# A change to a kernel

A Trainium2 kernel in raw Bass for eight cores. Each change is traced through the code before it is run; then its result is given, and at the end why.

## The inputs

From the reference program:

~~~python
kernel_name = 'mk_prb_d1_jaxref_2048_5848e3'
def setup_inputs(seed: int = 0):
    np.random.seed(seed)
    _w = jnp.asarray
    def _L0_attn_setup():
        import jax, jax.numpy as jnp
        import numpy as np
        HIDDEN = 2048
        NUM_HEADS = 16
        HEAD_DIM = HIDDEN // NUM_HEADS
        SCALE = HEAD_DIM ** (-0.5)
        key = jax.random.key(seed)
        ks = jax.random.split(key, 5)
        B, S = (2, 2048)
        init = HIDDEN ** (-0.5)
        return {'hidden_states': jax.random.normal(ks[0], (B, S, HIDDEN), dtype=jnp.float32), 'Wq': jax.random.normal(ks[1], (HIDDEN, HIDDEN), dtype=jnp.float32) * init, 'Wk': jax.random.normal(ks[2], (HIDDEN, HIDDEN), dtype=jnp.float32) * init, 'Wv': jax.random.normal(ks[3], (HIDDEN, HIDDEN), dtype=jnp.float32) * init, 'Wo': jax.random.normal(ks[4], (HIDDEN, HIDDEN), dtype=jnp.float32) * init}
    _L0_attn_in = _L0_attn_setup()
    def _L0_ffn_setup():
        import jax, jax.numpy as jnp
        import numpy as np
        B_, S, D = (4, 4096, 2048)
        OUT = 2048
        E, R = (8, 16)
        ALPHA = 32.0
        SCALING = ALPHA / R
        key = jax.random.key(seed)
        ks = jax.random.split(key, 6)
        x = jax.random.normal(ks[0], (B_, S, D), dtype=jnp.float32)
        W_base = jax.random.normal(ks[1], (OUT, D), dtype=jnp.float32) * D ** (-0.5)
        b_base = jax.random.normal(ks[2], (OUT,), dtype=jnp.float32) * 0.01
        router_W = jax.random.normal(ks[3], (E, D), dtype=jnp.float32) * D ** (-0.5)
        A = jax.random.normal(ks[4], (E, R, D), dtype=jnp.float32) * D ** (-0.5)
        Bw = jax.random.normal(ks[5], (E, OUT, R), dtype=jnp.float32) * 0.02
        return {'x': x, 'W_base': W_base, 'b_base': b_base, 'router_W': router_W, 'A': A, 'Bw': Bw}
    _L0_ffn_in = _L0_ffn_setup()
    _d = {
        "L0_attn_hidden_states": _L0_attn_in["hidden_states"],
        "L0_attn_Wq": _L0_attn_in["Wq"],
        "L0_attn_Wk": _L0_attn_in["Wk"],
        "L0_attn_Wv": _L0_attn_in["Wv"],
        "L0_attn_Wo": _L0_attn_in["Wo"],
        "L0_ffn_W_base": _L0_ffn_in["W_base"],
        "L0_ffn_b_base": _L0_ffn_in["b_base"],
        "L0_ffn_router_W": _L0_ffn_in["router_W"],
        "L0_ffn_A": _L0_ffn_in["A"],
        "L0_ffn_Bw": _L0_ffn_in["Bw"],
    }
    _x0 = _d["L0_attn_hidden_states"]
    _d["L0_attn_hidden_states"] = jax.random.normal(jax.random.fold_in(jax.random.key(seed), 1), (4, 2048, 2048), dtype=_x0.dtype)
    del _x0
    return _d
~~~

## The kernel

This version passes the check below. Parts that the changes do not touch are left out, as marked.

~~~python
import numpy as np
import ml_dtypes
import concourse.bass as bass
import concourse.mybir as mybir
from contextlib import ExitStack
from concourse.bass_utils import run_bass_kernel_spmd
F32 = mybir.dt.float32
BF16 = mybir.dt.bfloat16
AF = mybir.ActivationFunctionType
ALU = mybir.AluOpType
AX = mybir.AxisListType
D = 2048
S = 2048
SO = 1024
H = 16
E = 8
R = 16
NC_ = 16
TW = 256
NX = S // TW
XT = NC_ * TW
NT = S // 128
ER = E * R
AW = ER + E
WC = NC_ * 128
SCALE = 128.0 ** -0.5
SHIFT = -24.0
EPS = 1e-5
LAG = 3
NP = 5
SPLIT = (0, 1, 2, 3)
BY_ROW = (5, 6, 7)
PRO = (("V", 0), ("V", 1), ("V", 2), ("V", 3), ("K", 0), ("Q", 0), ("V", 4), ("V", 5), ("V", 6), ("V", 7), ("K", 1),
       ("Q", 1), ("V", 8), ("V", 9), ("V", 10), ("V", 11), ("K", 2), ("V", 12), ("V", 13))
def pro_evicted(m):
    n = sum(kind == "V" for kind, _ in PRO[:m + 1])
    return n, m + 1 - n
def slot_units(h):
    if h == 0:
        return [("K", 0, 16), ("K", 1, 16), ("S", 7, 1), ("K", 2, 16), ("V0", 14, 16), ("V0", 15, 16), ("K0", 3, 16),
                ("Q", 0, 16), ("Q", 1, 16), ("K", 3, 16)] + [("V", i, 16) for i in range(4)]
    if h < 15:
        units = [("K", s, 16) for s in range(4)] + [("Q", s, 16) for s in range(2)]
        if h < 12:
            units += [("V", 4 * (h % 4) + i, 16) for i in range(4)]
        return units
    return [("A", t, 4) for t in range(8)] + [("B", 0, 16), ("T", 0, 2), ("B", 1, 16)]
def ticks_after(h, t):
    total = sum(u[2] for u in slot_units(h))
    steps = 15 if 12 <= h < 15 else 16
    return min(total, -(-total * (t + 1) // steps))
def units_ending(h, t):
    out, at = [], 0
    before = ticks_after(h, t - 1) if t > 0 else 0
    for i, u in enumerate(slot_units(h)):
        at += u[2]
        if before < at <= ticks_after(h, t):
            out.append(i)
    return out
UNITS_BEFORE = [sum(len([u for u in slot_units(k) if u[0] != "B"]) for k in range(h)) for h in range(16)]
def unit_done(h, kind, idx):
    return UNITS_BEFORE[h] + [u[:2] for u in slot_units(h)].index((kind, idx)) + 1
def kq_done(h):
    return unit_done(h, "K", 3) if h == 0 else unit_done(h, "Q", 1)
def means_before(i):
    return i + sum(k < i for k in SPLIT)
def turn(h, t):
    return 16 * h + t + max(h - 1, 0) + (1 if h >= 1 and t >= 2 else 0)
def sum_turn(h):
    return 16 * (h + 1) + 2 + h if h < 15 else turn(15, 15) + 1
def build():
    nc = bass.Bass("TRN2", target_bir_lowering=False)
    x_d = nc.dram_tensor("x", [NX, 128, XT], F32, kind="ExternalInput").ap()
    wq_d = nc.dram_tensor("wq", [H, 128, WC], F32, kind="ExternalInput").ap()
    wk_d = nc.dram_tensor("wk", [H, 128, WC], F32, kind="ExternalInput").ap()
    wv_d = nc.dram_tensor("wv", [4, 4, 128, WC], F32, kind="ExternalInput").ap()
    wo_d = nc.dram_tensor("wo", [NC_, 128, WC], F32, kind="ExternalInput").ap()
    wb_d = nc.dram_tensor("wb", [NC_, 128, WC], F32, kind="ExternalInput").ap()
    aw_d = nc.dram_tensor("aw", [128, NC_ * AW], F32, kind="ExternalInput").ap()
    bw_d = nc.dram_tensor("bw", [ER, D], F32, kind="ExternalInput").ap()
    bb_d = nc.dram_tensor("bb", [128, NC_], F32, kind="ExternalInput").ap()
    eye_d = nc.dram_tensor("eye", [128, 128], BF16, kind="ExternalInput").ap()
    xt_d = nc.dram_tensor("xt", [len(BY_ROW), 128, 2, D], F32, kind="ExternalInput").ap()
    y_d = nc.dram_tensor("y", [D, SO], F32, kind="ExternalOutput").ap()
    with ExitStack() as top:
        EC = top.enter_context
        def sb(name, shape, dt):
            return EC(nc.sbuf_tensor(name, shape, dt))
# ... lines 89 to 103 left out
        ones_s = sb("ones_s", [128, 128], BF16)
# ... lines 105 to 111 left out
        dm_s = sb("dm_s", [128, TW], BF16)
        dr_s = sb("dr_s", [128, TW], BF16)
# ... lines 114 to 122 left out
        mb_s = scr[:, 6 * TW:8 * TW]
        rb_s = scr[:, 8 * TW:16 * TW]
        xt_s = (attn_s[:, 12 * 1024:16 * 1024], attn_s[:, XT:2 * XT])
        stg_s = v_s[:, 0:NT * 512].bitcast(F32)
        P0 = EC(nc.psum_tensor("P0", [128, 1024], F32))
        P1 = EC(nc.psum_tensor("P1", [128, 1024], F32))
        PAV = EC(nc.psum_tensor("PAV", [128, 1024], F32))
        PPJ = EC(nc.psum_tensor("PPJ", [128, 1024], F32))
        PS = (P0, P1)
        def bank(b):
            return (P0, P1, PAV, PPJ)[b // 2][:, (b % 2) * 512:(b % 2 + 1) * 512]
        def pro_psum(m):
            return bank(4 + (m + 1) % 4)
        def sem(name):
            return EC(nc.semaphore(name))
        d_x = [sem(f"d_x{i}") for i in range(2 * NX)]
        d_xt = [sem(f"d_xt{i}") for i in range(len(BY_ROW))]
        d_wv = [sem(f"d_wv{i}") for i in range(4)]
        d_wk = [sem(f"d_wk{i}") for i in range(2)]
        d_wq = [sem(f"d_wq{i}") for i in range(2)]
        d_wo = [sem(f"d_wo{i}") for i in range(8)]
        d_xr = [sem(f"d_xr{i}") for i in range(4)]
        d_y = [sem(f"d_y{i}") for i in range(4)]
        d_aw, d_bw, d_bb, d_eye = (sem(n) for n in ("d_aw", "d_bw", "d_bb", "d_eye"))
        s_bn, s_mv, s_dm, s_dr, s_c2, a_lt, a_rt, a_ac, a_mv = (
            sem(n) for n in ("s_bn", "s_mv", "s_dm", "s_dr", "s_c2", "a_lt", "a_rt", "a_ac", "a_mv"))
        s_const, s_mp, s_mean, s_cen, s_sp, s_r, s_kq, s_xn, s_ev, s_rt, s_coll, s_norm, s_y = (
            sem(n) for n in ("s_const", "s_mp", "s_mean", "s_cen", "s_sp", "s_r", "s_kq", "s_xn", "s_ev", "s_rt",
                             "s_coll", "s_norm", "s_y"))
        a_warm, a_sq, a_ln, a_rstd, a_ev, a_turn, a_rec = (
            sem(n) for n in ("a_warm", "a_sq", "a_ln", "a_rstd", "a_ev", "a_turn", "a_rec"))
        t_m1, t_m2, t_s1, t_s2, t_r, t_pro, t_unit, t_sc, t_av, t_sum, t_base, t_y = (
            sem(n) for n in ("t_m1", "t_m2", "t_s1", "t_s2", "t_r", "t_pro", "t_unit", "t_sc", "t_av", "t_sum",
                             "t_base", "t_y"))
        xn4 = xn_s[:].rearrange("p (t c k) -> p t c k", c=NC_, k=TW)
        def xslice(c, s):
            if s < 2:
                return xn_s[:, 2 * s * XT:(2 * s + 2) * XT].rearrange("p (t c k) -> p t c k", c=NC_, k=128)[:, :, c, :]
            return xn4[:, 2 * s:2 * s + 2, c, :]
        def pair(buf, o, c):
            return buf[:, o:o + XT].rearrange("p (t c k) -> p t c k", c=NC_, k=128)[:, :, c, :]
        def xtok(c, t):
            if t // 2 in SPLIT:
                o = t * (XT // 2) + c * 128
                return xn_s[:, o:o + 128]
            o = (t // 2) * XT + c * TW + (t % 2) * 128
            return xn_s[:, o:o + 128]
        def two(ap, s=0):
            return ap.rearrange("p (a b) -> p a b", b=128 if s < 2 else TW)
        def wslot(i):
            return w_s[:, i * WC:(i + 1) * WC]
        def wk(h, c):
            return wslot(4 + 2 * (h % 2))[:, c * 128:(c + 1) * 128]
        def wq(h, c):
            return wslot(5 + 2 * (h % 2))[:, c * 128:(c + 1) * 128]
        def wv(c):
            return w_s[:, c * 512:(c + 1) * 512]
        def kbuf(h):
            return k_s[:, (h % 2) * S:(h % 2 + 1) * S]
        def qbuf(h):
            return q_s[:, (h % 2) * SO:(h % 2 + 1) * SO]
        def vbuf(g, t):
            o = ((g % 2) * NT + t) * 512
            return v_s[:, o:o + 512]
        def pbuf(i):
            return p_s[:, (i % NP) * SO:(i % NP + 1) * SO]
        def sumbuf(h):
            return sum_s[:, (h % 2) * SO:(h % 2 + 1) * SO]
        def ybank(u):
            return bank(((6, 7), (0, 1), (2, 3), (4, 5))[u // 2 % 4][u % 2])
        def xres(u):
            return stg_s[:, (u % 4) * 512:(u % 4 + 1) * 512]
        def yout(u):
            return stg_s[:, (4 + u % 4) * 512:(5 + u % 4) * 512]
        block = EC(nc.Block())
        @block.sync
        def _(e):
            e.dma_start(out=eye_s[:], in_=eye_d).then_inc(d_eye, 16)
            e.dma_start(out=bb_s[:], in_=bb_d).then_inc(d_bb, 16)
            for u in range(32):
# ... lines 203 to 207 left out
                for i in range(2):
                    src = x_d[2 * s + i].rearrange("p (h w) -> p h w", h=2)[:, :, j * 128:(j + 1) * 128]
                    dst = xres(u)[:, i * TW:(i + 1) * TW].rearrange("p (h k) -> p h k", h=2)
                    e.dma_start(out=dst, in_=src).then_inc(d_xr[u % 4], 16)
        @block.gpsimd
        def _(e):
            def load_x(i):
                for half in range(2):
                    o = i * XT + half * (XT // 2)
                    e.dma_start(out=xn_s[:, o:o + XT // 2], in_=x_d[i, :, half * (XT // 2):(half + 1) * (XT // 2)]
                                ).then_inc(d_x[2 * i + half], 16)
            def load_wv(g):
                for part in range(4):
                    e.dma_start(out=wslot(part), in_=wv_d[g, part]).then_inc(d_wv[part], 16)
            def load_wkq(h):
                e.dma_start(out=wslot(4 + 2 * (h % 2)), in_=wk_d[h]).then_inc(d_wk[h % 2], 16)
                e.dma_start(out=wslot(5 + 2 * (h % 2)), in_=wq_d[h]).then_inc(d_wq[h % 2], 16)
            def load_wo(n):
                src = (wb_d, wo_d)[n % 2][n // 2]
                e.dma_start(out=wslot(n % 8), in_=src).then_inc(d_wo[n % 8], 16)
# ... lines 228 to 270 left out
        def _(e):
# ... lines 272 to 277 left out
            def xchunks(i, half):
                o = i * XT + half * (XT // 2)
                if i in SPLIT:
                    return xn_s[:, o:o + XT // 2].rearrange("p (c k) -> p c k", k=128)
                return xn_s[:, o:o + XT // 2].rearrange("p (c k) -> p c k", k=TW)
            def rows(buf, i):
                return buf[:, i * TW:(i + 1) * TW].unsqueeze(1).to_broadcast([128, NC_ // 2, TW])
            def token_rows(buf, t, n):
                return buf[:, t * 128:(t + 1) * 128].unsqueeze(1).to_broadcast([128, n, 128])
            def token_parts(t):
                e.wait_ge(t_m1, t - 3)
                if t >= 5:
                    e.wait_ge(t_m2, t)
                e.tensor_copy(mp_s[:, 0:128], bank(0)[:, 0:128]).then_inc(s_mp, 1)
                e.wait_ge(s_mp, 2 * (t - 4) + 1)
                e.tensor_sub(mp_s[:, TW:TW + 128], bank(0)[:, 0:128], mp_s[:, 0:128]).then_inc(s_mp, 1)
            def mean_parts(i):
                e.wait_ge(t_m1, 5)
                e.wait_ge(t_m2, means_before(i))
                e.tensor_copy(mp_s[:, 0:TW], bank(0)[:, 0:TW]).then_inc(s_mp, 1)
                e.wait_ge(s_mp, 9)
                e.tensor_sub(mp_s[:, TW:2 * TW], bank(0)[:, 0:TW], mp_s[:, 0:TW]).then_inc(s_mp, 1)
            def centre(i):
                e.wait_ge(t_m2, means_before(i) + 1)
                e.wait_ge(s_cen, 2 * i)
                e.tensor_copy(mb_s[:, (i % 2) * TW:(i % 2 + 1) * TW], bank(1)[:, 0:TW]).then_inc(s_mean, 1)
                e.wait_ge(s_mean, means_before(i) + 1)
                for half in range(2):
                    if i in BY_ROW:
                        e.wait_ge(d_x[2 * i + half], 16)
                    e.tensor_sub(xchunks(i, half), xchunks(i, half), rows(mb_s, i % 2)).then_inc(s_cen, 1)
            def centre_tokens(t):
                e.wait_ge(t_m2, t + 1)
                if t >= 4:
                    e.wait_ge(s_cen, t - 3)
                e.tensor_copy(mb_s[:, (t % 4) * 128:(t % 4 + 1) * 128], bank(1)[:, 0:128]).then_inc(s_mean, 1)
                e.wait_ge(s_mean, t + 1)
                for k in range(2):
                    o = t * (XT // 2) + k * (XT // 4)
                    part = xn_s[:, o:o + XT // 4].rearrange("p (c k) -> p c k", k=128)
                    e.tensor_sub(part, part, token_rows(mb_s, t % 4, 8)).then_inc(s_cen if k else s_c2, 1)
            def square_parts(i):
                e.wait_ge(t_s1, i + 1)
                if i >= 1:
                    e.wait_ge(t_s2, i)
                e.tensor_copy(sp_s[:, 0:TW], bank(2)[:, 0:TW]).then_inc(s_sp, 1)
                e.wait_ge(s_sp, 2 * i + 1)
                e.tensor_sub(sp_s[:, TW:2 * TW], bank(2)[:, 0:TW], sp_s[:, 0:TW]).then_inc(s_sp, 1)
            def by_token(i):
                e.wait_ge(t_r, i + 1)
                e.tensor_copy(r_s[:, 2 * i:2 * i + 2], bank(3)[:, TW:TW + 2]).then_inc(s_r, 1)
            def row_moments(i, k):
                n = BY_ROW.index(i)
                if k == 0:
                    e.wait_ge(d_xt[n], 16)
                if n >= 1:
                    e.wait_ge(s_mv, 2 * n)
                for j in range(4):
                    e.bn_stats(out=bn_s[:, (4 * k + j) * 6:(4 * k + j + 1) * 6],
                               in_=xt_s[n % 2][:, k * D + j * 512:k * D + (j + 1) * 512]).then_inc(s_bn, 1)
                e.wait_ge(s_bn, 8 * n + 4 * k + 4)
                o = 2 * (2 * n + k)
                e.bn_aggr(out=mv_s[:, o:o + 2], in_=bn_s[:, 24 * k:24 * k + 24]).then_inc(s_mv, 1)
            def diagonals(i):
                n = BY_ROW.index(i)
                e.wait_ge(d_eye, 16)
                e.wait_ge(s_mv, 2 * n + 1 if i == 7 else 2 * n + 2)
                if i == 7:
                    e.wait_ge(a_mv, 1)
                if n >= 1:
                    e.wait_ge(t_s2, i)
                for k in range(2):
                    o = 2 * (2 * n + k)
                    e.tensor_scalar(dm_s[:, k * 128:(k + 1) * 128], eye_s[:], mv_s[:, o:o + 1], 1.0,
                                    ALU.mult, ALU.mult).then_inc(s_dm, 1)
                e.wait_ge(a_rt, n + 1)
                for k in range(2):
                    e.tensor_scalar(dr_s[:, k * 128:(k + 1) * 128], eye_s[:], r_s[:, 2 * i + k:2 * i + k + 1], 1.0,
                                    ALU.mult, ALU.mult).then_inc(s_dr, 1)
            def evict_kq(kind, s):
                m = PRO.index((kind, s))
                e.wait_ge(t_pro, m + 1)
                e.wait_ge(a_rstd, 2 * s + 2)
                dst = kbuf(0) if kind == "K" else qbuf(0)
                e.tensor_mul(dst[:, s * 512:(s + 1) * 512], pro_psum(m), rb_s[:, s * 512:(s + 1) * 512]
                             ).then_inc(s_kq, 1)
            def scale(i, halves=(0, 1)):
                if i < 6:
                    e.wait_ge(t_pro, (6, 6, 12, 12, 17, 17)[i])
                else:
                    e.wait_ge(t_unit, unit_done(0, "K0", 3))
                if i < 7:
                    e.wait_ge(a_rstd, i + 1)
                else:
                    e.wait_ge(s_ev, unit_done(0, "S", 7))
                if i not in BY_ROW:
                    e.wait_ge(a_sq, 2 * i + 2)
                e.wait_ge(s_cen, 2 * i + 2)
                for half in halves:
                    by = token_rows(rb_s, 2 * i + half, NC_) if i in SPLIT else rows(rb_s, i)
                    e.tensor_mul(xchunks(i, half), xchunks(i, half), by).then_inc(s_xn, 1)
            centre_tokens(0)
            centre_tokens(1)
            centre_tokens(2)
            square_parts(0)
            centre_tokens(3)
            by_token(0)
# ... lines 385 to 406 left out
            evict_kq("K", 1)
            by_token(3)
            square_parts(4)
            row_moments(5, 1)
            evict_kq("Q", 1)
            diagonals(5)
            centre(5)
            by_token(4)
            row_moments(6, 0)
            row_moments(6, 1)
            diagonals(6)
            centre(6)
            row_moments(7, 0)
            evict_kq("K", 2)
            scale(2)
            scale(3)
            diagonals(7)
            scale(4)
            scale(5)
            def collapse(g):
                h, t = g // 16, g % 16
                e.wait_ge(a_turn, turn(h, t) + 1)
                if t == 0:
                    if h >= 2:
                        e.wait_ge(t_sum, h - 1)
                    e.tensor_copy(sumbuf(h), pbuf(g)).then_inc(s_coll, 1)
                else:
                    e.wait_ge(s_coll, g)
                    e.tensor_add(sumbuf(h), sumbuf(h), pbuf(g)).then_inc(s_coll, 1)
            def normalise(h):
                e.wait_ge(a_rec, h + 1)
                e.wait_ge(t_av, 16 * (h + 1))
                e.tensor_mul(attn_s[:, h * SO:(h + 1) * SO], PAV[:], rec_s[:]).then_inc(s_norm, 1)
            def evict(h, i):
                kind, idx, _ = slot_units(h)[i]
                n = UNITS_BEFORE[h] + (8 if kind == "T" else i)
                src = bank(7 if kind == "T" else 6 + n % 2)
                e.wait_ge(t_unit, n + 1)
                if kind == "K":
                    e.wait_ge(t_sc, 16 * h)
                    e.tensor_copy(kbuf(h + 1)[:, idx * 512:(idx + 1) * 512], src).then_inc(s_ev, 1)
                if kind == "Q":
                    e.wait_ge(t_sc, 16 * h)
                    e.tensor_copy(qbuf(h + 1)[:, idx * 512:(idx + 1) * 512], src).then_inc(s_ev, 1)
                if kind == "V":
                    g = h // 4 + 1
                    if g >= 2:
                        e.wait_ge(t_av, 64 * (g - 1))
                    e.tensor_copy(vbuf(g, idx), src).then_inc(s_ev, 1)
                if kind == "A":
                    mk = mk_s[:, idx * E:(idx + 1) * E]
                    e.reduce_max(mx_s[:, idx:idx + 1], src[:, ER:AW], axis=AX.X).then_inc(s_rt, 1)
                    e.wait_ge(s_rt, 2 * idx + 1)
                    e.tensor_scalar(mk, src[:, ER:AW], mx_s[:, idx:idx + 1], 2.0,
                                    ALU.is_equal, ALU.mult).then_inc(s_rt, 1)
                    e.wait_ge(s_rt, 2 * idx + 2)
                    e.tensor_mul(hm_s[:, idx * 128:(idx + 1) * 128].rearrange("p (a b) -> p a b", b=R),
                                 src[:, 0:ER].rearrange("p (a b) -> p a b", b=R),
                                 mk.unsqueeze(2).to_broadcast([128, E, R])).then_inc(s_ev, 1)
                if kind == "T":
                    e.tensor_copy(ht_s[:], src.bitcast(BF16)).then_inc(s_ev, 1)
                if kind == "S":
                    e.wait_ge(s_cen, 14)
                    e.tensor_copy(mb_s[:, TW:2 * TW], src[:, 0:TW]).then_inc(s_mean, 1)
                    e.tensor_copy(rb_s[:, 7 * TW:8 * TW], src[:, TW:2 * TW]).then_inc(s_ev, 1)
                    e.wait_ge(s_mean, means_before(NX))
                    for half in range(2):
                        e.wait_ge(d_x[14 + half], 16)
                        e.tensor_sub(xchunks(7, half), xchunks(7, half), rows(mb_s, 1)).then_inc(s_cen, 1)
                if kind == "V0":
                    e.wait_ge(a_rt, 3)
                    e.tensor_scalar(vbuf(0, idx), src, r_s[:, idx:idx + 1], 1.0, ALU.mult, ALU.mult).then_inc(s_ev, 1)
                if kind == "K0":
                    e.wait_ge(a_rstd, 7)
                    e.wait_ge(s_ev, unit_done(0, "S", 7))
                    e.tensor_mul(kbuf(0)[:, 3 * 512:4 * 512], src, rb_s[:, 3 * 512:4 * 512]).then_inc(s_ev, 1)
            for h in range(H):
                for t in range(16):
                    if h + t > 0:
                        collapse(16 * h + t - 1)
                    if h == 0 and t in (7, 8):
                        scale(t - 1)
                    for i in units_ending(h, t):
                        if slot_units(h)[i][0] != "B":
                            evict(h, i)
                    if h >= 1 and t == 2:
                        normalise(h - 1)
            collapse(255)
            normalise(15)
            e.wait_ge(d_bb, 16)
            for u in range(31):
                j = u // 2
                e.wait_ge(t_y, u + 1)
                e.wait_ge(d_xr[u % 4], 32 * (u // 4 + 1))
                if u >= 4:
                    e.wait_ge(d_y[u % 4], 16 * (u // 4))
                e.scalar_tensor_tensor(yout(u), ybank(u), bb_s[:, j:j + 1], xres(u),
                                       ALU.add, ALU.add).then_inc(s_y, 1)
# ... lines 505 to 513 left out
        def _(e):
            e.wait_ge(s_const, 1)
            e.activation(warm_s[:], c_s[:, 2:3], AF.Exp, bias=c_s[:, 2:3]).then_inc(a_warm, 1)
            def square(i, half):
                e.wait_ge(s_cen, 2 * i + half + 1)
                if i >= 2:
                    e.wait_ge(t_s1, i - 1)
                o, q = i * XT + half * (XT // 2), (i % 2) * XT + half * (XT // 2)
                e.activation(sq_s[:, q:q + XT // 2], xn_s[:, o:o + XT // 2], AF.Square,
                             bias=c_s[:, 2:3]).then_inc(a_sq, 1)
            def rstd(i):
                e.wait_ge(t_s2, i + 1)
                if i >= 1:
                    e.wait_ge(a_rstd, i)
                e.activation(ln_s, bank(3)[:, 0:TW], AF.Ln, bias=c_s[:, 1:2]).then_inc(a_ln, 1)
                e.wait_ge(a_ln, i + 1)
                e.activation(rb_s[:, i * TW:(i + 1) * TW], ln_s, AF.Exp, bias=c_s[:, 2:3],
                             scale=-0.5).then_inc(a_rstd, 1)
            def last_row_moments():
                rows, o = xt_s[0][:, D:2 * D], 2 * (2 * 2 + 1)
                e.wait_ge(d_xt[2], 16)
                e.activation(rows, rows, AF.Copy, accum_out=ac_s[:, 0:1]).then_inc(a_ac, 1)
                e.wait_ge(a_ac, 1)
                e.activation(mv_s[:, o:o + 1], ac_s[:, 0:1], AF.Copy, scale=1.0 / D).then_inc(a_ac, 1)
                e.activation(ac_s[:, 1:2], ac_s[:, 0:1], AF.Copy, scale=-1.0 / D).then_inc(a_ac, 1)
                e.wait_ge(a_ac, 3)
                e.activation(rows, rows, AF.Square, bias=ac_s[:, 1:2], accum_out=ac_s[:, 2:3]).then_inc(a_ac, 1)
                e.wait_ge(a_ac, 4)
                e.activation(mv_s[:, o + 1:o + 2], ac_s[:, 2:3], AF.Copy, scale=1.0 / D).then_inc(a_mv, 1)
            def row_rstd(i):
                n = BY_ROW.index(i)
                e.wait_ge(s_mv, 2 * n + 1 if i == 7 else 2 * n + 2)
                if i == 7:
                    e.wait_ge(a_mv, 1)
                if n >= 1:
                    e.wait_ge(a_rt, n)
                e.activation(lt_s[:], mv_s[:, 4 * n:4 * n + 4].rearrange("p (k v) -> p k v", v=2)[:, :, 1], AF.Ln,
                             bias=c_s[:, 1:2]).then_inc(a_lt, 1)
                e.wait_ge(a_lt, n + 1)
                e.activation(r_s[:, 2 * i:2 * i + 2], lt_s[:], AF.Exp, bias=c_s[:, 2:3], scale=-0.5).then_inc(a_rt, 1)
            def spread_rstd(i):
                e.wait_ge(t_s2, i + 1)
                e.activation(rb_s[:, i * TW:(i + 1) * TW], bank(2)[:, 0:TW], AF.Copy).then_inc(a_rstd, 1)
            def evict_v(*tiles):
                for t in tiles:
                    m = PRO.index(("V", t))
                    e.wait_ge(t_pro, m + 1)
                    if t // 2 not in BY_ROW:
                        e.wait_ge(s_r, t // 2 + 1)
                    else:
                        e.wait_ge(a_rt, BY_ROW.index(t // 2) + 1)
                    e.activation(vbuf(0, t), pro_psum(m), AF.Copy, scale=r_s[:, t:t + 1]).then_inc(a_ev, 1)
            for i in range(2):
                square(i, 0)
# ... lines 568 to 575 left out
            evict_v(4, 5)
            square(4, 0)
            rstd(3)
            square(4, 1)
            evict_v(6, 7)
            row_rstd(5)
            rstd(4)
            spread_rstd(5)
            evict_v(8, 9, 10)
            row_rstd(6)
            evict_v(11)
            spread_rstd(6)
            last_row_moments()
            evict_v(12, 13)
            row_rstd(7)
            def recip(h):
                e.wait_ge(t_sum, h + 1)
                if h >= 1:
                    e.wait_ge(s_norm, h)
                e.activation(rec_s[:], PS[sum_turn(h) % 2][:], AF.Ln, bias=c_s[:, 2:3]).then_inc(a_turn, 1)
                e.wait_ge(a_turn, sum_turn(h) + 1)
                e.activation(rec_s[:], rec_s[:], AF.Exp, bias=c_s[:, 2:3], scale=-1.0).then_inc(a_rec, 1)
            for h in range(H):
                for t in range(16):
                    g = 16 * h + t
                    e.wait_ge(t_sc, g + 1)
# ... lines 602 to 604 left out
                    e.activation(pbuf(g), PS[turn(h, t) % 2][:], AF.Exp, bias=c_s[:, 0:1],
                                 scale=SCALE).then_inc(a_turn, 1)
                    if h >= 1 and t == 1:
                        recip(h - 1)
# ... lines 609 to 619 left out
            for i in range(4):
                e.wait_ge(d_y[i], 16 * (9 if i == 3 else 8))
        @block.tensor
        def _(e):
            e.wait_ge(s_const, 1)
            def quarter(out, c):
                return out[32 * (c % 4):32 * (c % 4) + 32, 0:TW]
            def spin(n):
                for _ in range(n):
                    e.matmul(bank(0)[:, 0:128], lhsT=ones_s[:], rhs=ones_s[:], start=True, stop=True)
            def mean_tokens(t):
                if t >= 1:
                    e.wait_ge(s_mean, t)
                e.wait_ge(d_x[t], 16)
                for c in range(NC_):
                    last = e.matmul(bank(1)[:, 0:128], lhsT=mean_s[:], rhs=xtok(c, t),
                                    start=(c == 0), stop=(c == NC_ - 1))
                last.then_inc(t_m2, 1)
            def token_parts(t):
                e.wait_ge(d_x[t], 16)
                if t >= 5:
                    e.wait_ge(s_mp, 2 * (t - 4))
                for c in range(NC_):
                    last = e.matmul(quarter(bank(0), c)[:, 0:128], lhsT=mean_s[:, 0:32], rhs=xtok(c, t),
                                    start=(c < 4), stop=(c >= NC_ - 4), tile_position=(0, 32 * (c % 4)))
                last.then_inc(t_m1, 1)
            def token_mean(t):
                e.wait_ge(s_mean, t)
                for k in range(2):
                    e.wait_ge(s_mp, 2 * (t - 4) + k + 1)
                    last = e.matmul(bank(1)[:, 0:128], lhsT=comb_s[:], rhs=mp_s[:, k * TW:k * TW + 128],
                                    start=(k == 0), stop=(k == 1))
                last.then_inc(t_m2, 1)
            def mean_parts(i):
                e.wait_ge(s_mp, 8)
                for c in range(NC_):
                    if c % 8 == 0:
                        e.wait_ge(d_x[2 * i + c // 8], 16)
                    last = e.matmul(quarter(bank(0), c), lhsT=mean_s[:, 0:32], rhs=xn4[:, i, c, :],
                                    start=(c < 4), stop=(c >= NC_ - 4), tile_position=(0, 32 * (c % 4)))
                last.then_inc(t_m1, 1)
            def mean(i):
                e.wait_ge(s_mean, means_before(i))
                for k in range(2):
                    e.wait_ge(s_mp, 8 + k + 1)
                    last = e.matmul(bank(1)[:, 0:TW], lhsT=comb_s[:], rhs=mp_s[:, k * TW:(k + 1) * TW],
                                    start=(k == 0), stop=(k == 1))
                last.then_inc(t_m2, 1)
            def square_parts(i):
                if i >= 1:
                    e.wait_ge(s_sp, 2 * i)
                for c in range(NC_):
                    if c % 8 == 0:
                        e.wait_ge(a_sq, 2 * i + (2 if i in SPLIT else c // 8 + 1))
                    o = (i % 2) * XT + c * TW
                    out, src = quarter(bank(2), c), sq_s[:, o:o + TW]
                    if i in SPLIT:
                        out, src = out.rearrange("p (a b) -> p a b", b=128), pair(sq_s, (i % 2) * XT, c)
                    last = e.matmul(out, lhsT=mean_s[:, 0:32], rhs=src,
                                    start=(c < 4), stop=(c >= NC_ - 4), tile_position=(0, 32 * (c % 4)))
                last.then_inc(t_s1, 1)
            def variance(i):
                if i >= 1:
                    e.wait_ge(a_ln, i)
                    e.wait_ge(s_r, i)
                for k in range(2):
                    e.wait_ge(s_sp, 2 * i + k + 1)
                    last = e.matmul(bank(3)[:, 0:TW], lhsT=comb_s[:], rhs=sp_s[:, k * TW:(k + 1) * TW],
                                    start=(k == 0), stop=(k == 1))
                last.then_inc(t_s2, 1)
            def by_token(i):
                e.wait_ge(a_rstd, i + 1)
                for k in range(2):
                    o = i * TW + k * 128
                    last = e.matmul(bank(3)[:, TW + k:TW + k + 1], lhsT=rb_s[0:1, o:o + 128], rhs=ones_s[0:1, 0:1],
                                    start=True, stop=True)
                last.then_inc(t_r, 1)
            def spread_mean(i):
                n = BY_ROW.index(i)
                e.wait_ge(s_mean, means_before(i))
                e.wait_ge(s_dm, 2 * n + 2)
                e.matmul(bank(1)[:, 0:TW], lhsT=ones_s[:], rhs=dm_s[:], start=True, stop=True).then_inc(t_m2, 1)
            def spread_dev(i):
                n = BY_ROW.index(i)
                if n == 0:
                    e.wait_ge(s_sp, 10)
                else:
                    e.wait_ge(a_rstd, i)
                e.wait_ge(s_dr, 2 * n + 2)
                e.matmul(bank(2)[:, 0:TW], lhsT=ones_s[:], rhs=dr_s[:], start=True, stop=True).then_inc(t_s2, 1)
            def pro_bank(m):
                if m >= 4:
                    v, kq = pro_evicted(m - 4)
                    if PRO[m - 4][0] == "V":
                        e.wait_ge(a_ev, v)
                    else:
                        e.wait_ge(s_kq, kq)
                return pro_psum(m)
            def pro_v(t):
                out = pro_bank(PRO.index(("V", t)))
                for c in range(NC_):
                    if t // 2 in SPLIT and c == 0:
                        e.wait_ge(s_c2, t + 1)
                    if t // 2 in SPLIT and c == 8:
                        e.wait_ge(s_cen, t + 1)
                    if t // 2 not in SPLIT and c % 8 == 0:
                        e.wait_ge(s_cen, 2 * (t // 2) + c // 8 + 1)
                    last = e.matmul(out, lhsT=xtok(c, t), rhs=wv(c), start=(c == 0), stop=(c == NC_ - 1))
                    if c == NC_ - 1:
# ... lines 729 to 731 left out
            def pro_kq(kind, s):
                out = pro_bank(PRO.index((kind, s)))
                e.wait_ge(s_cen, 4 * s + 4)
                w = wk if kind == "K" else wq
                for c in range(NC_):
                    last = e.matmul(two(out, s), lhsT=w(0, c), rhs=xslice(c, s), start=(c == 0), stop=(c == NC_ - 1))
                    if c == NC_ - 1:
                        last.then_inc(t_pro, 1)
                    if c % 4 == 3 and c < NC_ - 1:
                        yield
            def quarters(unit, n):
                for _ in range(n):
                    next(unit)
            def rest(unit):
                for _ in unit:
                    pass
            outs = [pro_bank(t) for t in range(4)]
            def v_part(t, part):
                e.wait_ge(d_wv[part], 16)
                if part < 2:
                    e.wait_ge(s_c2, t + 1)
                else:
                    e.wait_ge(s_cen, t + 1)
                for c in range(4 * part, 4 * part + 4):
                    last = e.matmul(outs[t], lhsT=xtok(c, t), rhs=wv(c), start=(c == 0), stop=(c == NC_ - 1))
                if part == 3:
                    last.then_inc(t_pro, 1)
            mean_tokens(0)
            spin(10)
            mean_tokens(1)
            spin(24)
            v_part(0, 0)
            v_part(1, 0)
            spin(16)
            mean_tokens(2)
            square_parts(0)
            v_part(2, 0)
            variance(0)
            mean_tokens(3)
            by_token(0)
            spin(8)
            v_part(3, 0)
            for t in range(4):
                v_part(t, 1)
            square_parts(1)
            for t in range(4):
                v_part(t, 2)
            variance(1)
            for t in range(4):
                v_part(t, 3)
            e.wait_ge(d_wk[0], 16)
            rest(pro_kq("K", 0))
            e.wait_ge(d_wq[0], 16)
            unit = pro_kq("Q", 0)
            by_token(1)
            token_parts(4)
            quarters(unit, 2)
# ... lines 789 to 841 left out
            rest(pro_v(12))
            rest(pro_v(13))
            def base(j, s, out):
                n = 2 * j
                e.wait_ge(d_wo[n % 8], 16 * (n // 8 + 1))
                for c in range(NC_):
                    last = e.matmul(two(out, s), lhsT=wslot(n % 8)[:, c * 128:(c + 1) * 128], rhs=xslice(c, s),
                                    start=(c == 0), stop=False)
                    if c == NC_ - 1 and s == 1:
                        last.then_inc(t_base, 1)
                    yield
            def fill(h):
                for i, (kind, idx, _) in enumerate(slot_units(h)):
                    n = UNITS_BEFORE[h] + (8 if kind == "T" else i)
                    if kind == "B":
                        e.wait_ge(s_ev, UNITS_BEFORE[15] + 7 + 2 * idx)
                        yield from base(0, idx, ybank(idx))
                        continue
                    out = bank(7 if kind == "T" else 6 + n % 2)
                    if n < 2:
                        e.wait_ge(a_ev, pro_evicted(len(PRO) - 2 + n)[0])
                    else:
                        e.wait_ge(s_ev, n - 1)
                    if kind == "K":
                        if idx == 0:
                            e.wait_ge(d_wk[(h + 1) % 2], 16 * ((h + 1) // 2 + 1))
                        if h == 0:
                            e.wait_ge(s_xn, 4 * idx + 4)
                        for c in range(NC_):
                            last = e.matmul(two(out, idx), lhsT=wk(h + 1, c), rhs=xslice(c, idx),
                                            start=(c == 0), stop=(c == NC_ - 1))
                            if c == NC_ - 1:
                                last.then_inc(t_unit, 1)
                            yield
                    if kind == "Q":
                        if idx == 0:
                            e.wait_ge(d_wq[(h + 1) % 2], 16 * ((h + 1) // 2 + 1))
                        for c in range(NC_):
                            last = e.matmul(two(out, idx), lhsT=wq(h + 1, c), rhs=xslice(c, idx),
                                            start=(c == 0), stop=(c == NC_ - 1))
                            if c == NC_ - 1:
                                last.then_inc(t_unit, 1)
                            yield
                    if kind == "V":
                        for c in range(NC_):
# ... lines 887 to 889 left out
                            if c == NC_ - 1:
                                last.then_inc(t_unit, 1)
                            yield
                    if kind == "A":
                        if idx == 0:
                            e.wait_ge(d_aw, 16)
                        for c in range(NC_):
                            last = e.matmul(out[:, 0:AW], lhsT=xtok(c, idx), rhs=aw_s[:, c * AW:(c + 1) * AW],
                                            start=(c == 0), stop=(c == NC_ - 1))
                            if c == NC_ - 1:
                                last.then_inc(t_unit, 1)
                            if c % 4 == 3:
                                yield
                    if kind == "S":
                        e.wait_ge(s_dm, 6)
                        e.matmul(out[:, 0:TW], lhsT=ones_s[:], rhs=dm_s[:], start=True, stop=True)
                        e.wait_ge(s_dr, 6)
                        e.matmul(out[:, TW:2 * TW], lhsT=ones_s[:], rhs=dr_s[:], start=True, stop=True
                                 ).then_inc(t_unit, 1)
                        yield
                    if kind == "V0":
                        for c in range(NC_):
                            if c % 8 == 0:
                                e.wait_ge(s_cen, 15 + c // 8)
                            last = e.matmul(out, lhsT=xtok(c, idx), rhs=wv(c), start=(c == 0), stop=(c == NC_ - 1))
                            if c == NC_ - 1:
                                last.then_inc(t_unit, 1)
                            yield
                    if kind == "K0":
                        for c in range(NC_):
                            last = e.matmul(two(out, idx), lhsT=wk(0, c), rhs=xslice(c, idx),
                                            start=(c == 0), stop=(c == NC_ - 1))
                            if c == NC_ - 1:
                                last.then_inc(t_unit, 1)
                            yield
                    if kind == "T":
                        e.wait_ge(d_eye, 16)
                        e.wait_ge(s_ev, UNITS_BEFORE[15] + 8)
                        for t in range(8):
                            last = e.transpose(out.bitcast(BF16)[:, t * 128:(t + 1) * 128],
                                               hm_s[:, t * 128:(t + 1) * 128], eye_s[:])
                            if t == 7:
                                last.then_inc(t_unit, 1)
                            if t % 4 == 3:
                                yield
            def scores(h, t):
                if t == 0:
                    if h == 0:
                        e.wait_ge(s_kq, 4)
                        e.wait_ge(s_mean, means_before(7))
                    else:
                        e.wait_ge(s_ev, kq_done(h - 1))
                if h == 0 and t == 8:
                    e.wait_ge(s_kq, 5)
                if h == 0 and t == 12:
                    e.wait_ge(s_ev, unit_done(0, "K0", 3))
                if turn(h, t) == 1:
                    e.wait_ge(s_r, 5)
# ... lines 948 to 950 left out
                for s in range(2):
                    last = e.matmul(PS[turn(h, t) % 2][:, s * 512:(s + 1) * 512],
                                    lhsT=kbuf(h)[:, t * 128:(t + 1) * 128], rhs=qbuf(h)[:, s * 512:(s + 1) * 512],
                                    start=True, stop=True)
                last.then_inc(t_sc, 1)
            def weighted(g):
                h, t = g // 16, g % 16
                e.wait_ge(a_turn, turn(h, t) + 1)
                if t == 0:
                    if h == 0:
                        e.wait_ge(a_ev, 14)
                        e.wait_ge(s_kq, 5)
                    else:
                        e.wait_ge(s_norm, h)
                        if h % 4 == 0:
                            e.wait_ge(s_ev, UNITS_BEFORE[h])
                if h == 0 and t >= 14:
                    e.wait_ge(s_ev, unit_done(0, "V0", t))
                for s in range(2):
                    last = e.matmul(PAV[:, s * 512:(s + 1) * 512],
                                    lhsT=vbuf(h // 4, t)[:, (h % 4) * 128:(h % 4 + 1) * 128],
                                    rhs=pbuf(g)[:, s * 512:(s + 1) * 512], start=(t == 0), stop=(t == 15))
                last.then_inc(t_av, 1)
            def row_sums(h):
                e.wait_ge(s_coll, 16 * (h + 1))
                e.wait_ge(a_turn, sum_turn(h) - 1)
                for s in range(2):
                    last = e.matmul(PS[sum_turn(h) % 2][:, s * 512:(s + 1) * 512], lhsT=ones_s[:],
                                    rhs=sumbuf(h)[:, s * 512:(s + 1) * 512], start=True, stop=True)
                last.then_inc(t_sum, 1)
# ... lines 981 to 1038 left out
def _heads(w):
    w = np.asarray(w, np.float32).reshape(NC_, 128, NC_, 128)
    return np.ascontiguousarray(w.transpose(0, 3, 2, 1)).reshape(NC_, 128, WC)
def kernel(L0_attn_hidden_states, L0_attn_Wq, L0_attn_Wk, L0_attn_Wv,
# ... lines 1043 to 1045 left out
    B = x.shape[0]
# ... lines 1047 to 1061 left out
    for core in range(2 * B):
# ... lines 1063 to 1075 left out
    for core in range(2 * B):
# ... lines 1077 to 1080 left out
~~~

## The check

Each version is built for the chip and then run in the instruction-level simulator with its race detector on. The run must end, and the outputs must be finite and agree with the reference within bounds. A version can fail by a data race, a semaphore race, a deadlock, NaN or inf, wrong values, a read of memory that it has not written, or a refusal by the build. The simulator fills memory that was never written with NaN and refuses most reads of bytes that still belong to an earlier tile. The race detector takes semaphore waits and drains, with what follows from them, as order. Queue order serves between TensorE's matmuls and transposes, except in the row-tile case below; on another engine it does not order a compute instruction's write after an earlier compute instruction's read, whatever the distance. It also counts as data races, when nothing orders them, two engines on one PSUM bank and 32-partition quadrant, reads included; two matmuls from different row tiles of one tiling mode into one bank and quadrant; and two Pool instructions in which different Q7 cores both read or both write the same 16 partitions, the cores being counted from each operand's start partition. A wait on an engine's compute instruction covers its earlier compute instructions. Most reads of SBUF or PSUM bytes last written under another tensor's name are refused, padding included.

## Change 1, to the kernel above

~~~diff
--- before.py
+++ after.py
@@ -57,9 +57,11 @@
         if before < at <= ticks_after(h, t):
             out.append(i)
     return out
-UNITS_BEFORE = [sum(len([u for u in slot_units(k) if u[0] != "B"]) for k in range(h)) for h in range(16)]
+def counted(h):
+    return [u[:2] for u in slot_units(h) if u[0] not in "BS"]
+UNITS_BEFORE = [sum(len(counted(k)) for k in range(h)) for h in range(16)]
 def unit_done(h, kind, idx):
-    return UNITS_BEFORE[h] + [u[:2] for u in slot_units(h)].index((kind, idx)) + 1
+    return UNITS_BEFORE[h] + counted(h).index((kind, idx)) + 1
 def kq_done(h):
     return unit_done(h, "K", 3) if h == 0 else unit_done(h, "Q", 1)
 def means_before(i):
@@ -132,7 +134,7 @@
         def bank(b):
             return (P0, P1, PAV, PPJ)[b // 2][:, (b % 2) * 512:(b % 2 + 1) * 512]
         def pro_psum(m):
-            return bank(4 + (m + 1) % 4)
+            return bank(4 + m % 4)
         def sem(name):
             return EC(nc.semaphore(name))
         d_x = [sem(f"d_x{i}") for i in range(2 * NX)]
@@ -144,8 +146,8 @@
         d_xr = [sem(f"d_xr{i}") for i in range(4)]
         d_y = [sem(f"d_y{i}") for i in range(4)]
         d_aw, d_bw, d_bb, d_eye = (sem(n) for n in ("d_aw", "d_bw", "d_bb", "d_eye"))
-        s_bn, s_mv, s_dm, s_dr, s_c2, a_lt, a_rt, a_ac, a_mv = (
-            sem(n) for n in ("s_bn", "s_mv", "s_dm", "s_dr", "s_c2", "a_lt", "a_rt", "a_ac", "a_mv"))
+        s_bn, s_mv, s_dm, s_dr, s_c2, s_rb, a_lt, a_rt, a_ac, a_mv = (
+            sem(n) for n in ("s_bn", "s_mv", "s_dm", "s_dr", "s_c2", "s_rb", "a_lt", "a_rt", "a_ac", "a_mv"))
         s_const, s_mp, s_mean, s_cen, s_sp, s_r, s_kq, s_xn, s_ev, s_rt, s_coll, s_norm, s_y = (
             sem(n) for n in ("s_const", "s_mp", "s_mean", "s_cen", "s_sp", "s_r", "s_kq", "s_xn", "s_ev", "s_rt",
                              "s_coll", "s_norm", "s_y"))
@@ -369,7 +371,7 @@
                 if i < 7:
                     e.wait_ge(a_rstd, i + 1)
                 else:
-                    e.wait_ge(s_ev, unit_done(0, "S", 7))
+                    e.wait_ge(s_rb, 1)
                 if i not in BY_ROW:
                     e.wait_ge(a_sq, 2 * i + 2)
                 e.wait_ge(s_cen, 2 * i + 2)
@@ -416,13 +418,12 @@
             row_moments(6, 1)
             diagonals(6)
             centre(6)
-            row_moments(7, 0)
-            evict_kq("K", 2)
             scale(2)
             scale(3)
+            evict_kq("K", 2)
+            row_moments(7, 0)
+            scale(4)
             diagonals(7)
-            scale(4)
-            scale(5)
             def collapse(g):
                 h, t = g // 16, g % 16
                 e.wait_ge(a_turn, turn(h, t) + 1)
@@ -439,8 +440,19 @@
                 e.tensor_mul(attn_s[:, h * SO:(h + 1) * SO], PAV[:], rec_s[:]).then_inc(s_norm, 1)
             def evict(h, i):
                 kind, idx, _ = slot_units(h)[i]
-                n = UNITS_BEFORE[h] + (8 if kind == "T" else i)
-                src = bank(7 if kind == "T" else 6 + n % 2)
+                if kind == "S":
+                    e.wait_ge(t_m2, means_before(NX))
+                    e.wait_ge(s_cen, 14)
+                    e.wait_ge(t_s2, NX)
+                    e.tensor_copy(mb_s[:, TW:2 * TW], bank(4)[:, 0:TW]).then_inc(s_mean, 1)
+                    e.tensor_copy(rb_s[:, 7 * TW:8 * TW], bank(4)[:, TW:2 * TW]).then_inc(s_rb, 1)
+                    e.wait_ge(s_mean, means_before(NX))
+                    for half in range(2):
+                        e.wait_ge(d_x[14 + half], 16)
+                        e.tensor_sub(xchunks(7, half), xchunks(7, half), rows(mb_s, 1)).then_inc(s_cen, 1)
+                    return
+                n = unit_done(h, kind, idx) - 1
+                src = bank(7 if kind == "T" else 6 + (n + 1) % 2)
                 e.wait_ge(t_unit, n + 1)
                 if kind == "K":
                     e.wait_ge(t_sc, 16 * h)
@@ -465,20 +477,12 @@
                                  mk.unsqueeze(2).to_broadcast([128, E, R])).then_inc(s_ev, 1)
                 if kind == "T":
                     e.tensor_copy(ht_s[:], src.bitcast(BF16)).then_inc(s_ev, 1)
-                if kind == "S":
-                    e.wait_ge(s_cen, 14)
-                    e.tensor_copy(mb_s[:, TW:2 * TW], src[:, 0:TW]).then_inc(s_mean, 1)
-                    e.tensor_copy(rb_s[:, 7 * TW:8 * TW], src[:, TW:2 * TW]).then_inc(s_ev, 1)
-                    e.wait_ge(s_mean, means_before(NX))
-                    for half in range(2):
-                        e.wait_ge(d_x[14 + half], 16)
-                        e.tensor_sub(xchunks(7, half), xchunks(7, half), rows(mb_s, 1)).then_inc(s_cen, 1)
                 if kind == "V0":
                     e.wait_ge(a_rt, 3)
                     e.tensor_scalar(vbuf(0, idx), src, r_s[:, idx:idx + 1], 1.0, ALU.mult, ALU.mult).then_inc(s_ev, 1)
                 if kind == "K0":
                     e.wait_ge(a_rstd, 7)
-                    e.wait_ge(s_ev, unit_done(0, "S", 7))
+                    e.wait_ge(s_rb, 1)
                     e.tensor_mul(kbuf(0)[:, 3 * 512:4 * 512], src, rb_s[:, 3 * 512:4 * 512]).then_inc(s_ev, 1)
             for h in range(H):
                 for t in range(16):
@@ -489,6 +493,8 @@
                     for i in units_ending(h, t):
                         if slot_units(h)[i][0] != "B":
                             evict(h, i)
+                    if h == 0 and t == 1:
+                        scale(5)
                     if h >= 1 and t == 2:
                         normalise(h - 1)
             collapse(255)
@@ -585,8 +591,9 @@
             row_rstd(6)
             evict_v(11)
             spread_rstd(6)
+            evict_v(12)
             last_row_moments()
-            evict_v(12, 13)
+            evict_v(13)
             row_rstd(7)
             def recip(h):
                 e.wait_ge(t_sum, h + 1)
@@ -766,13 +773,13 @@
             mean_tokens(2)
             square_parts(0)
             v_part(2, 0)
+            mean_tokens(3)
             variance(0)
-            mean_tokens(3)
-            by_token(0)
             spin(8)
             v_part(3, 0)
             for t in range(4):
                 v_part(t, 1)
+            by_token(0)
             square_parts(1)
             for t in range(4):
                 v_part(t, 2)
@@ -851,15 +858,25 @@
                         last.then_inc(t_base, 1)
                     yield
             def fill(h):
-                for i, (kind, idx, _) in enumerate(slot_units(h)):
-                    n = UNITS_BEFORE[h] + (8 if kind == "T" else i)
+                for kind, idx, _ in slot_units(h):
+                    if kind == "S":
+                        e.wait_ge(s_kq, 5)
+                        e.wait_ge(s_dm, 6)
+                        e.matmul(bank(4)[:, 0:TW], lhsT=ones_s[:], rhs=dm_s[:], start=True, stop=True
+                                 ).then_inc(t_m2, 1)
+                        e.wait_ge(s_dr, 6)
+                        e.matmul(bank(4)[:, TW:2 * TW], lhsT=ones_s[:], rhs=dr_s[:], start=True, stop=True
+                                 ).then_inc(t_s2, 1)
+                        yield
+                        continue
                     if kind == "B":
                         e.wait_ge(s_ev, UNITS_BEFORE[15] + 7 + 2 * idx)
                         yield from base(0, idx, ybank(idx))
                         continue
-                    out = bank(7 if kind == "T" else 6 + n % 2)
+                    n = unit_done(h, kind, idx) - 1
+                    out = bank(7 if kind == "T" else 6 + (n + 1) % 2)
                     if n < 2:
-                        e.wait_ge(a_ev, pro_evicted(len(PRO) - 2 + n)[0])
+                        e.wait_ge(a_ev, pro_evicted(len(PRO) - 4 + 3 * n)[0])
                     else:
                         e.wait_ge(s_ev, n - 1)
                     if kind == "K":
@@ -900,13 +917,6 @@
                                 last.then_inc(t_unit, 1)
                             if c % 4 == 3:
                                 yield
-                    if kind == "S":
-                        e.wait_ge(s_dm, 6)
-                        e.matmul(out[:, 0:TW], lhsT=ones_s[:], rhs=dm_s[:], start=True, stop=True)
-                        e.wait_ge(s_dr, 6)
-                        e.matmul(out[:, TW:2 * TW], lhsT=ones_s[:], rhs=dr_s[:], start=True, stop=True
-                                 ).then_inc(t_unit, 1)
-                        yield
                     if kind == "V0":
                         for c in range(NC_):
                             if c % 8 == 0:
@@ -960,6 +970,7 @@
                     if h == 0:
                         e.wait_ge(a_ev, 14)
                         e.wait_ge(s_kq, 5)
+                        e.wait_ge(s_rb, 1)
                     else:
                         e.wait_ge(s_norm, h)
                         if h % 4 == 0:
~~~

### Trace

1. The hunks, in order.
 - `counted(h)` drops "B" and "S" from unit numbering. `UNITS_BEFORE` and `unit_done` follow.
 - `pro_psum(m)` becomes `bank(4 + m % 4)`, which moves the prologue over banks 4 to 7.
 - The semaphore `s_rb` is new.
 - `scale(7)` waits on `s_rb`.
 - The VectorE prologue tail is reordered, and `scale(5)` leaves it.
 - `evict` handles "S" first, from bank 4, with `t_m2`, `t_s2`, `s_mean`, `s_rb`. Other units use `6 + (n + 1) % 2`.
 - The old "S" branch goes, and "K0" waits on `s_rb`.
 - `scale(5)` is called at h=0, t=1.
 - ScalarE splits `evict_v(12, 13)` around `last_row_moments`.
 - TensorE issues `mean_tokens(3)` before `variance(0)`, and `by_token(0)` after part 1 of V.
 - `fill` writes "S" to bank 4, with new bank parity and first waits.
 - `weighted(0)` also waits `s_rb` 1.

2. Numbering. Slot 0 counts K0 n=0, K1 n=1, K2 n=2, V0 14 n=3, V0 15 n=4, K0/3 n=5, Q0 n=6, Q1 n=7, K3 n=8, V0..3 n=9..12, so 13 units. Slots 1 to 11 count 10 each and 12 to 14 count 6 each: `UNITS_BEFORE[15]` = 13+110+18 = 141, formerly 142. Every pair in a slot is unique, so `.index` is unambiguous. "S" increments neither `t_unit` nor `s_ev` now, so both counters still advance once per counted unit.

3. Does slot 15 keep its banks? A0 has n=141 and bank 6+142%2 = 6; A7 has n=148 and bank 7. T has n=149, is fixed to bank 7 and waits `s_ev` 149, after A7's eviction. B0 writes `ybank(0)` = bank 6 after `s_ev` 148, which is A6 (bank 6) evicted. B1 writes bank 7 after 150, which is T evicted. The parity shift cancels the lost unit.

4. Prologue banks. For m=0..3 the banks are 4,5,6,7. For later m, `pro_bank` waits for m-4, which has the same residue, so any rotation is safe. The last users are m=15 (V11) bank 7, m=16 (K2) bank 4, m=17 (V12) bank 5 and m=18 (V13) bank 6.

5. Is `fill`'s first use ordered behind them? n=0 writes bank 7 and waits `pro_evicted(15)[0]`; PRO[:16] has V0 to V11, so `a_ev` 12, exactly V11's eviction. n=1 writes bank 6 and waits `pro_evicted(18)[0]` = 14, which is V13. n=2 writes bank 7 and waits `s_ev` 1, which is n=0 evicted. In general unit n waits for n-2, which has the same bank. `evict` uses the same expression for its source, so the two sides agree.

6. Unit "S" in bank 4. K2's reader is VectorE's `evict_kq("K", 2)`, the fifth `s_kq` increment (K0, Q0, K1, Q1, K2). `e.wait_ge(s_kq, 5)` stands before the first matmul. The two matmuls write columns 0:256 and 256:512, each with start=True. By the Trainium skill's PSUM page, `first_mm` clears bits and not data, and neither column range accumulates afterwards, so the first result survives.

7. Does VectorE read bank 4 while TensorE is between the two matmuls? `t_m2`: tokens 0 to 7 give 8, tile 4 gives 9, spreads 5 and 6 give 11, "S" gives 12 = `means_before(8)`. `t_s2`: variances 0 to 4 give 5, spreads 5 and 6 give 7, "S" gives 8 = `NX`. Both waits precede `tensor_copy(mb_s..., bank(4)[:, 0:TW])`, and `t_s2` comes from the second matmul, so no overlap remains. The other printed waits on those counters need lower values and all increments come from TensorE, so no wait is met by a stray increment.

8. The next writer of bank 4 is `weighted(0)`, into `PAV`. `e.wait_ge(s_rb, 1)` is met by the second copy, and a wait on an engine's compute instruction covers its earlier compute instructions, so both reads are finished. Bank 5 (V12) is covered by `a_ev` 14. This closes the bank conflict.

9. Can that new wait close a cycle? Slot 0 totals 209 ticks. `ticks_after`: t=0 14, t=1 27, t=2 40. K0 ends at 16 (t=1), K1 at 32 and "S" at 33 (both t=2). VectorE reaches "S" at t=2 after `collapse(1)` and K1's eviction; these need the first two exponentials and `t_unit` 2. The "S" matmuls need `s_dm` 6, `s_dr` 6 and `s_kq` 5, all set before VectorE's main loop. The TensorE main loop is left out; with `LAG = 3` the first `weighted` would belong to t=3, and nothing printed puts it ahead of tick 33. No printed cycle is found.

10. Readers of what "S" writes. `mb_s[:, TW:2*TW]` was last read by `centre(5)`; `s_cen` 14 covers it. The subtraction waits `s_mean` 12. `rb_s` tile 7 is read by `scale(7)` and by "K0", both behind `s_rb` 1. V0's TensorE reads wait `s_cen` 15 and 16, from the two subtractions. `scores(0,0)` waits `s_kq` 4 and `s_mean` 11, met before the loop.

11. The VectorE reorder. `scale(2)` and `scale(3)` wait `t_pro` 12, which covers Q1, K1 and V4 to V7, the unscaled readers of those tiles. `scale(4)` waits `t_pro` 17, which covers K2 (m=16). TensorE's K2 needs `s_cen` 12 and `a_ev` 9, both independent of these scales. `row_moments(7, 0)` still waits `d_xt[2]` and `s_mv` 4. `diagonals(7)` needs `s_mv` 5, `a_mv` 1, `t_s2` 7, `a_rt` 3; its `s_mv` comes from `row_moments(7, 0)` just before.

12. `scale(5)` at t=1: it waits `t_pro` 17, `a_rstd` 6 and `s_cen` 12, all prologue values, and takes `s_xn` to 12. K2's unit waits `s_xn` 12 from tick 34, in t=2. K1 needs 8, from scales 0 to 3. Then `scale(6)` at t=7 waits `t_unit` 6: K0/3 ends at tick 97, inside t=7 (93 to 105), and itself needs only `s_ev` 4, which is V0 14, evicted at t=4. No cycle.

13. ScalarE split. `evict_v(12)` waits `t_pro` 18 and `a_rt` 2; TensorE's V12 needs `a_ev` 10 and `s_cen` 14. Neither depends on `last_row_moments`. `evict_v(13)` needs `t_pro` 19, whose bank needs `a_ev` 11. The counts 13 and 14 keep their order.

14. TensorE's early reorder. `mean_tokens(3)` waits `s_mean` 3, from `centre_tokens(2)`, ahead of VectorE's `square_parts(0)`; the latter needs `t_s1` 1, already issued. Bank 1's previous reader is covered by `s_mean` 3. `variance(0)` then gets `s_sp` 1 and 2.

15. Could delayed `by_token(0)` stall VectorE in a ring? It now follows `v_part(t, 1)`, which needs `d_wv[1]` and `s_c2` up to 4. `s_c2` 4 comes from `centre_tokens(3)`, which VectorE issues before its own `by_token(0)`. The weight load's surroundings are left out; no printed wait ties it to VectorE. Bank 3 is still protected: `a_rstd` 1 follows the Ln read, and `variance(1)` waits `s_r` 1, which follows the copy.

16. New operands: the "S" copies are fp32 PSUM reads by VectorE into SBUF, each with one PSUM input, which is legal. The left-out waits of the GpSimd queue may use unit numbers; they are not visible.

17. Weighing. The riskiest new access is "S" in bank 4, between K2's eviction and `weighted(0)`; `s_kq` 5, `t_s2` 8 and `s_rb` 1 close it on all sides. Remaining doubt lies in unseen lines with fixed counts. No fault follows from the printed lines, so a pass is the forecast.

Verdict before the run: it passes the check (chance of passing: 88 in 100).

### Result

The version passed the check.

## Why change 1 passed

A near version failed with a data race:

~~~text
PsumBankConflict: PSUM bank conflict (core 0): DVE READ(PAV) and the earlier PE WRITE(PAV) both use PSUM bank 4, partitions 0-31, and nothing orders them: the earlier instruction is PE instruction #660 and engine DVE is only synchronized with PE instructions through #659.
Prior Instruction I-4072 :  PE Matmult out=[dt.float32@PAV_set+256:[[1024, 128], [1, 256]]] in=[dt.bfloat16@dr_s_set:[[256, 128], [1, 256]], dt.bfloat16@ones_s_set:[[128, 128], [1, 128]]] start_tensor_calc=True stop_tensor_calc=True tile_size=(128, 128) tile_position=(0, 0)  update:S[t_s2]++1
[cut]
~~~

From that version to this one:

~~~diff
--- before.py
+++ after.py
@@ -135,5 +135,5 @@
             return (P0, P1, PAV, PPJ)[b // 2][:, (b % 2) * 512:(b % 2 + 1) * 512]
         def pro_psum(m):
-            return bank(4 + (m + 1) % 4)
+            return bank(4 + m % 4)
         def sem(name):
             return EC(nc.semaphore(name))
@@ -444,6 +444,6 @@
                     e.wait_ge(t_m2, means_before(NX))
                     e.wait_ge(s_cen, 14)
+                    e.wait_ge(t_s2, NX)
                     e.tensor_copy(mb_s[:, TW:2 * TW], bank(4)[:, 0:TW]).then_inc(s_mean, 1)
-                    e.wait_ge(t_s2, NX)
                     e.tensor_copy(rb_s[:, 7 * TW:8 * TW], bank(4)[:, TW:2 * TW]).then_inc(s_rb, 1)
                     e.wait_ge(s_mean, means_before(NX))
@@ -453,5 +453,5 @@
                     return
                 n = unit_done(h, kind, idx) - 1
-                src = bank(7 if kind == "T" else 6 + n % 2)
+                src = bank(7 if kind == "T" else 6 + (n + 1) % 2)
                 e.wait_ge(t_unit, n + 1)
                 if kind == "K":
@@ -861,5 +861,5 @@
                 for kind, idx, _ in slot_units(h):
                     if kind == "S":
-                        e.wait_ge(a_ev, 12)
+                        e.wait_ge(s_kq, 5)
                         e.wait_ge(s_dm, 6)
                         e.matmul(bank(4)[:, 0:TW], lhsT=ones_s[:], rhs=dm_s[:], start=True, stop=True
@@ -875,7 +875,7 @@
                         continue
                     n = unit_done(h, kind, idx) - 1
-                    out = bank(7 if kind == "T" else 6 + n % 2)
+                    out = bank(7 if kind == "T" else 6 + (n + 1) % 2)
                     if n < 2:
-                        e.wait_ge(a_ev, pro_evicted(len(PRO) - 2 + n)[0])
+                        e.wait_ge(a_ev, pro_evicted(len(PRO) - 4 + 3 * n)[0])
                     else:
                         e.wait_ge(s_ev, n - 1)
~~~

The place most likely to break is bank 4. Unit "S" now puts two matmuls there, the means in columns 0:256 and the deviations in columns 256:512, and VectorE copies both out. In the passing version `e.wait_ge(t_s2, NX)` stands before the first copy, `e.tensor_copy(mb_s[:, TW:2 * TW], bank(4)[:, 0:TW])`. `t_s2` reaches 8 only from the second matmul, so both TensorE writes are finished before VectorE reads anything.

The near version had that wait between the two copies. Of TensorE's counters, its first copy waited only for `t_m2` 12, which the first matmul gives. The message shows just this: the DVE read of `PAV` is synchronized with PE through #659, while PE #660, the matmul of `dr_s` into `PAV_set+256` with `S[t_s2]++1`, is unordered. The columns are disjoint, but the check counts bank and quadrant, and the PSUM page says that a collision there does not need the same bytes.

The near version also rotated the prologue banks differently and guarded bank 4 by `a_ev` 12. Here bank 4's last prologue user is K2, and `e.wait_ge(s_kq, 5)` covers its eviction. `e.wait_ge(s_rb, 1)` in `weighted` holds the next writer back until both copies are done.

On a chip. No chip run of this version is shown, and a pass in the simulator leaves that open.

The trace in hindsight. The forecast was right. Step 7 decided it: it asked whether VectorE reads bank 4 between the two matmuls and closed on `t_s2` 8, the wait whose later position failed in the near version. Steps 6 and 8 closed the earlier reader and the next writer.



Steps 9 and 15 rested partly on left-out lines: the TensorE main loop and the load of `d_wv`. Step 16 left the GpSimd queue's waits open, and step 17 left unseen fixed counts open. The pass settles these doubts for the simulator's check.

To carry over. When two matmuls fill different columns of one PSUM bank and quadrant for another engine, and the second does not itself wait for that engine's first read, check that the reader waits for the second matmul before its first read, and that the bank's earlier reader and next writer are each held by a wait.
